# Query/key RMS normalisation in the projection phase: reciprocal root moved to GpSimd as a power, ScalarE square root and VectorE reciprocal removed

A Trainium2 kernel in raw Bass, reviewed for correctness before it was run.

## The reference

~~~python
import numpy as np
import jax
import jax.numpy as jnp
def _softmax(x, axis=-1):
    return jax.nn.softmax(x, axis=axis)
def _gelu(x):
    return jax.nn.gelu(x, approximate=True)
def _silu(x):
    return jax.nn.silu(x)
def _sigmoid(x):
    return jax.nn.sigmoid(x)
def _layernorm(x, axis=-1, eps=1e-05):
    m = jnp.mean(x, axis=axis, keepdims=True)
    v = jnp.var(x, axis=axis, keepdims=True)
    return (x - m) / jnp.sqrt(v + eps)
def _scatter_add(tgt, idx, src, axis=0):
    return tgt.at[idx].add(src)
def _segment_sum(src, seg, n):
    return jax.ops.segment_sum(src, seg, n)
kernel_name = 'mk_recurrent_d2_jaxref_r8_56ee85'
def setup_inputs(seed: int=0):
    np.random.seed(seed)
    _w = jnp.asarray
    def _L0_attn_setup():
        import jax, jax.numpy as jnp
        import numpy as np
        import math
        N_HEAD = 8
        N_EMBD = 128
        HEAD_DIM = N_EMBD // N_HEAD // 2
        LAYER_IDX = 4
        LAMBDA_INIT = 0.8 - 0.6 * math.exp(-0.3 * LAYER_IDX)
        RMS_EPS = float(jnp.finfo(jnp.float32).eps)
        LN_EPS = 1e-05
        def rmsnorm(x):
            return x * jax.lax.rsqrt(jnp.mean(x * x, axis=-1, keepdims=True) + RMS_EPS)
        def layernorm(x):
            mu = jnp.mean(x, axis=-1, keepdims=True)
            var = jnp.mean(jnp.square(x - mu), axis=-1, keepdims=True)
            return (x - mu) * jax.lax.rsqrt(var + LN_EPS)
        def rope_tables(T, dim, dtype):
            inv_freq = 1.0 / 10000.0 ** (np.arange(0, dim, 2, dtype=np.float32) / dim)
            t = np.arange(T, dtype=np.float32)
            freqs = np.outer(t, inv_freq)
            return (jnp.asarray(np.cos(freqs), dtype), jnp.asarray(np.sin(freqs), dtype))
        def apply_rotary(x, cos, sin):
            d = x.shape[-1] // 2
            x1, x2 = (x[..., :d], x[..., d:])
            c = cos[None, :, None, :]
            s = sin[None, :, None, :]
            return jnp.concatenate([x1 * c + x2 * s, -x1 * s + x2 * c], axis=-1)
        key = jax.random.key(seed)
        ks = jax.random.split(key, 9)
        B, T, C = (4, 256, N_EMBD)
        scale = 1.0 / math.sqrt(C)
        return {'x': jax.random.normal(ks[0], (B, T, C), jnp.float32), 'Wq': jax.random.normal(ks[1], (C, C), jnp.float32) * scale, 'Wk': jax.random.normal(ks[2], (C, C), jnp.float32) * scale, 'Wv': jax.random.normal(ks[3], (C, C), jnp.float32) * scale, 'Wproj': jax.random.normal(ks[4], (C, C), jnp.float32) * scale, 'lq1': jax.random.normal(ks[5], (HEAD_DIM,), jnp.float32) * 0.1, 'lk1': jax.random.normal(ks[6], (HEAD_DIM,), jnp.float32) * 0.1, 'lq2': jax.random.normal(ks[7], (HEAD_DIM,), jnp.float32) * 0.1, 'lk2': jax.random.normal(ks[8], (HEAD_DIM,), jnp.float32) * 0.1}
    _L0_attn_in = _L0_attn_setup()
    def _L0_ffn_setup():
        import jax, jax.numpy as jnp
        import numpy as np
        BLOCK = 16
        _GRID = jnp.array([0.0, 0.5, 1.0, 1.5, 2.0, 3.0, 4.0, 6.0], dtype=jnp.float32)
        _MID = jnp.array([0.25, 0.75, 1.25, 1.75, 2.5, 3.5, 5.0], dtype=jnp.float32)
        def fp4_quant_dequant(x):
            shape = x.shape
            xb = x.reshape(shape[:-1] + (shape[-1] // BLOCK, BLOCK))
            scale = jnp.max(jnp.abs(xb), axis=-1, keepdims=True) / 6.0
            scale = jnp.maximum(scale, jnp.float32(1e-12))
            xn = xb / scale
            idx = jnp.searchsorted(_MID, jnp.abs(xn))
            q = _GRID[idx] * jnp.sign(xn) * scale
            return q.reshape(shape)
        def fp4_linear(x, w):
            xq = fp4_quant_dequant(x)
            wq = fp4_quant_dequant(w)
            return jnp.einsum('bsk,nk->bsn', xq, wq)
        key = jax.random.key(seed)
        k1, k2, k3, k4 = jax.random.split(key, 4)
        H, I = (128, 352)
        x = jax.random.normal(k1, (4, 512, H), dtype=jnp.float32)
        w_gate = jax.random.normal(k2, (I, H), dtype=jnp.float32) * 0.02
        w_up = jax.random.normal(k3, (I, H), dtype=jnp.float32) * 0.02
        w_down = jax.random.normal(k4, (H, I), dtype=jnp.float32) * 0.02
        return {'x': x, 'w_gate': w_gate, 'w_up': w_up, 'w_down': w_down}
    _L0_ffn_in = _L0_ffn_setup()
    def _L1_attn_setup():
        import jax, jax.numpy as jnp
        import numpy as np
        NUM_HEADS = 16
        EPS = 1e-12
        def _l2norm(t):
            n = jnp.linalg.norm(t, axis=-1, keepdims=True)
            return t / jnp.maximum(n, EPS)
        key = jax.random.key(seed)
        ks = jax.random.split(key, 5)
        N, C, d = (16, 128, 128)
        x = jax.random.normal(ks[0], (N, C, d), dtype=jnp.float32)
        Wq = jax.random.normal(ks[1], (d, d), dtype=jnp.float32) * 0.02
        Wk = jax.random.normal(ks[2], (d, d), dtype=jnp.float32) * 0.02
        Wv = jax.random.normal(ks[3], (d, d), dtype=jnp.float32) * 0.02
        Wo = jax.random.normal(ks[4], (d, d), dtype=jnp.float32) * 0.02
        norm_const = 0.5 * jnp.ones((1, NUM_HEADS, 1, 1), dtype=jnp.float32)
        return {'x': x, 'Wq': Wq, 'Wk': Wk, 'Wv': Wv, 'Wo': Wo, 'norm_const': norm_const}
    _L1_attn_in = _L1_attn_setup()
    def _L1_ffn_setup():
        import jax, jax.numpy as jnp
        import numpy as np
        TOP_K = 2
        key = jax.random.key(seed)
        k0, k1, k2, k3, k4 = jax.random.split(key, 5)
        B, S, H, I, E = (1, 512, 128, 256, 8)
        hidden_states = jax.random.normal(k0, (B, S, H), dtype=jnp.float32)
        wg = jax.random.normal(k1, (E, H), dtype=jnp.float32) * 0.02
        w1 = jax.random.normal(k2, (E, I, H), dtype=jnp.float32) * 0.02
        w3 = jax.random.normal(k3, (E, I, H), dtype=jnp.float32) * 0.02
        w2 = jax.random.normal(k4, (E, H, I), dtype=jnp.float32) * 0.02
        return {'hidden_states': hidden_states, 'wg': wg, 'w1': w1, 'w3': w3, 'w2': w2}
    _L1_ffn_in = _L1_ffn_setup()
    _d = {'L0_attn_x': _L0_attn_in['x'], 'L0_attn_Wq': _L0_attn_in['Wq'], 'L0_attn_Wk': _L0_attn_in['Wk'], 'L0_attn_Wv': _L0_attn_in['Wv'], 'L0_attn_Wproj': _L0_attn_in['Wproj'], 'L0_attn_lq1': _L0_attn_in['lq1'], 'L0_attn_lk1': _L0_attn_in['lk1'], 'L0_attn_lq2': _L0_attn_in['lq2'], 'L0_attn_lk2': _L0_attn_in['lk2'], 'L0_ffn_w_gate': _L0_ffn_in['w_gate'], 'L0_ffn_w_up': _L0_ffn_in['w_up'], 'L0_ffn_w_down': _L0_ffn_in['w_down'], 'L1_attn_Wq': _L1_attn_in['Wq'], 'L1_attn_Wk': _L1_attn_in['Wk'], 'L1_attn_Wv': _L1_attn_in['Wv'], 'L1_attn_Wo': _L1_attn_in['Wo'], 'L1_attn_norm_const': _L1_attn_in['norm_const'], 'L1_ffn_wg': _L1_ffn_in['wg'], 'L1_ffn_w1': _L1_ffn_in['w1'], 'L1_ffn_w3': _L1_ffn_in['w3'], 'L1_ffn_w2': _L1_ffn_in['w2']}
    _x0 = _d['L0_attn_x']
    _d['L0_attn_x'] = jax.random.normal(jax.random.fold_in(jax.random.key(seed), 1), (4, 1024, 128), dtype=_x0.dtype)
    del _x0
    return _d
def reference(L0_attn_x, L0_attn_Wq, L0_attn_Wk, L0_attn_Wv, L0_attn_Wproj, L0_attn_lq1, L0_attn_lk1, L0_attn_lq2, L0_attn_lk2, L0_ffn_w_gate, L0_ffn_w_up, L0_ffn_w_down, L1_attn_Wq, L1_attn_Wk, L1_attn_Wv, L1_attn_Wo, L1_attn_norm_const, L1_ffn_wg, L1_ffn_w1, L1_ffn_w3, L1_ffn_w2):
    def _L0_attn_ref(x, Wq, Wk, Wv, Wproj, lq1, lk1, lq2, lk2):
        import jax, jax.numpy as jnp
        import numpy as np
        import math
        N_HEAD = 8
        N_EMBD = 128
        HEAD_DIM = N_EMBD // N_HEAD // 2
        LAYER_IDX = 4
        LAMBDA_INIT = 0.8 - 0.6 * math.exp(-0.3 * LAYER_IDX)
        RMS_EPS = float(jnp.finfo(jnp.float32).eps)
        LN_EPS = 1e-05
        def rmsnorm(x):
            return x * jax.lax.rsqrt(jnp.mean(x * x, axis=-1, keepdims=True) + RMS_EPS)
        def layernorm(x):
            mu = jnp.mean(x, axis=-1, keepdims=True)
            var = jnp.mean(jnp.square(x - mu), axis=-1, keepdims=True)
            return (x - mu) * jax.lax.rsqrt(var + LN_EPS)
        def rope_tables(T, dim, dtype):
            inv_freq = 1.0 / 10000.0 ** (np.arange(0, dim, 2, dtype=np.float32) / dim)
            t = np.arange(T, dtype=np.float32)
            freqs = np.outer(t, inv_freq)
            return (jnp.asarray(np.cos(freqs), dtype), jnp.asarray(np.sin(freqs), dtype))
        def apply_rotary(x, cos, sin):
            d = x.shape[-1] // 2
            x1, x2 = (x[..., :d], x[..., d:])
            c = cos[None, :, None, :]
            s = sin[None, :, None, :]
            return jnp.concatenate([x1 * c + x2 * s, -x1 * s + x2 * c], axis=-1)
        B, T, C = x.shape
        H, hd = (N_HEAD, HEAD_DIM)
        q = (x @ Wq.T).reshape(B, T, 2 * H, hd)
        k = (x @ Wk.T).reshape(B, T, 2 * H, hd)
        v = (x @ Wv.T).reshape(B, T, H, 2 * hd)
        cos, sin = rope_tables(T, hd, x.dtype)
        q = apply_rotary(rmsnorm(q), cos, sin)
        k = apply_rotary(rmsnorm(k), cos, sin)
        q = jnp.transpose(q, (0, 2, 1, 3)) * (1.0 / math.sqrt(hd))
        k = jnp.transpose(k, (0, 2, 1, 3))
        v = jnp.transpose(v, (0, 2, 1, 3))
        scores = jnp.einsum('bhqd,bhkd->bhqk', q, k)
        causal = jnp.tril(jnp.ones((T, T), bool))
        scores = jnp.where(causal[None, None], scores, -jnp.inf)
        attn = jax.nn.softmax(scores.astype(jnp.float32), axis=-1).astype(scores.dtype)
        attn = attn.reshape(B, H, 2, T, T)
        lam1 = jnp.exp(jnp.sum(lq1 * lk1))
        lam2 = jnp.exp(jnp.sum(lq2 * lk2))
        lam = lam1 - lam2 + LAMBDA_INIT
        attn = attn[:, :, 0] - lam * attn[:, :, 1]
        out = jnp.einsum('bhqk,bhkd->bhqd', attn, v)
        out = layernorm(out) * (1.0 - LAMBDA_INIT)
        out = jnp.transpose(out, (0, 2, 1, 3)).reshape(B, T, C)
        return out @ Wproj.T
    def _L0_ffn_ref(x, w_gate, w_up, w_down):
        import jax, jax.numpy as jnp
        import numpy as np
        BLOCK = 16
        _GRID = jnp.array([0.0, 0.5, 1.0, 1.5, 2.0, 3.0, 4.0, 6.0], dtype=jnp.float32)
        _MID = jnp.array([0.25, 0.75, 1.25, 1.75, 2.5, 3.5, 5.0], dtype=jnp.float32)
        def fp4_quant_dequant(x):
            shape = x.shape
            xb = x.reshape(shape[:-1] + (shape[-1] // BLOCK, BLOCK))
            scale = jnp.max(jnp.abs(xb), axis=-1, keepdims=True) / 6.0
            scale = jnp.maximum(scale, jnp.float32(1e-12))
            xn = xb / scale
            idx = jnp.searchsorted(_MID, jnp.abs(xn))
            q = _GRID[idx] * jnp.sign(xn) * scale
            return q.reshape(shape)
        def fp4_linear(x, w):
            xq = fp4_quant_dequant(x)
            wq = fp4_quant_dequant(w)
            return jnp.einsum('bsk,nk->bsn', xq, wq)
        gate = fp4_linear(x, w_gate)
        y = fp4_linear(x, w_up)
        h = jax.nn.silu(gate) * y
        return fp4_linear(h, w_down)
    def _L1_attn_ref(x, Wq, Wk, Wv, Wo, norm_const):
        import jax, jax.numpy as jnp
        import numpy as np
        NUM_HEADS = 16
        EPS = 1e-12
        def _l2norm(t):
            n = jnp.linalg.norm(t, axis=-1, keepdims=True)
            return t / jnp.maximum(n, EPS)
        N, C, d = x.shape
        H = NUM_HEADS
        hd = d // H
        def proj(W):
            return (x @ W.T).reshape(N, C, H, hd).transpose(0, 2, 1, 3)
        q = _l2norm(proj(Wq))
        k = _l2norm(proj(Wk))
        v = proj(Wv)
        v = v / jnp.power(jnp.float32(C), jax.nn.sigmoid(norm_const))
        kv = jnp.einsum('nhcd,nhce->nhde', k, v)
        attn = jnp.einsum('nhcd,nhde->nhce', q, kv)
        out = attn.transpose(0, 2, 1, 3).reshape(N, C, d)
        return out @ Wo.T
    def _L1_ffn_ref(hidden_states, wg, w1, w3, w2):
        import jax, jax.numpy as jnp
        import numpy as np
        TOP_K = 2
        orig_shape = hidden_states.shape
        H = orig_shape[-1]
        E = wg.shape[0]
        x = hidden_states.reshape(-1, H)
        router_logits = x @ wg.T
        probs = jax.nn.softmax(router_logits, axis=-1)
        topk_w, topk_idx = jax.lax.top_k(probs, TOP_K)
        topk_w = topk_w / jnp.sum(topk_w, axis=-1, keepdims=True)
        expert_w = jnp.sum(jax.nn.one_hot(topk_idx, E, dtype=x.dtype) * topk_w[..., None], axis=1)
        h1 = jnp.einsum('th,eih->tei', x, w1)
        h3 = jnp.einsum('th,eih->tei', x, w3)
        y = jnp.einsum('tei,ehi->teh', jax.nn.silu(h1) * h3, w2)
        out = jnp.einsum('te,teh->th', expert_w, y)
        return out.reshape(orig_shape)
    x = L0_attn_x
    xn = _layernorm(x, axis=-1)
    s = _L0_attn_ref(xn, L0_attn_Wq, L0_attn_Wk, L0_attn_Wv, L0_attn_Wproj, L0_attn_lq1, L0_attn_lk1, L0_attn_lq2, L0_attn_lk2)
    g = _silu(_L0_ffn_ref(xn, L0_ffn_w_gate, L0_ffn_w_up, L0_ffn_w_down))
    x = x + s * g
    xn = _layernorm(x, axis=-1)
    s = _L1_attn_ref(xn, L1_attn_Wq, L1_attn_Wk, L1_attn_Wv, L1_attn_Wo, L1_attn_norm_const)
    g = _silu(_L1_ffn_ref(xn, L1_ffn_wg, L1_ffn_w1, L1_ffn_w3, L1_ffn_w2))
    x = x + s * g
    return x
_drawn_inputs = setup_inputs
def setup_inputs(seed=0):
    import zlib
    import numpy as np
    out = dict(_drawn_inputs(seed))
    spreads = {'L1_attn_norm_const': (0.5, 0.6)}
    factors = {'L0_attn_Wq': 8.0,
     'L0_attn_Wk': 8.0,
     'L0_attn_Wv': 8.0,
     'L0_attn_Wproj': 8.0,
     'L0_attn_lq1': 8.0,
     'L0_attn_lk1': 8.0,
     'L0_attn_lq2': 8.0,
     'L0_attn_lk2': 8.0,
     'L0_ffn_w_gate': 8.0,
     'L0_ffn_w_up': 8.0,
     'L0_ffn_w_down': 8.0,
     'L1_attn_Wq': 8.0,
     'L1_attn_Wk': 8.0,
     'L1_attn_Wv': 8.0,
     'L1_attn_Wo': 8.0,
     'L1_ffn_wg': 8.0,
     'L1_ffn_w1': 8.0,
     'L1_ffn_w3': 8.0,
     'L1_ffn_w2': 8.0}
    for name, (base, spread) in spreads.items():
        noise = np.random.default_rng([zlib.crc32(name.encode()), seed]).standard_normal(out[name].shape)
        drawn = base * np.exp(spread * noise) if base else spread * noise
        out[name] = jnp.asarray(drawn.astype(out[name].dtype))
    for name, factor in factors.items():
        out[name] = (out[name] * factor).astype(out[name].dtype)
    return out
~~~

## The kernel before

This version passed the check below.

Parts that the change does not touch are left out, as marked.

~~~python
import math
from contextlib import ExitStack, contextmanager
import numpy as np
import concourse.bass as bass
from concourse import mybir
F32 = mybir.dt.float32
F16 = mybir.dt.float16
U32 = mybir.dt.uint32
ALU = mybir.AluOpType
ACT = mybir.ActivationFunctionType
AX = mybir.AxisListType
ds = bass.ds
P = 128
BATCH, T, C = 4, 1024, 128
TILES = BATCH * T // P
GT = 4
GROUPS = TILES // GT
GN = GT * P
HEADS0 = 8
SUB = 2 * HEADS0
HD = 8
QUADS = 4
RB = P // QUADS
KB = T // P
QC = 512
NQC = T // QC
INNER = 352
BLK = 16
ICH = [(0, 128), (128, 128), (256, 96)]
HEADS1 = 16
EXPERTS, EI = 8, 256
SETS, SET = 2, BATCH // 2
SLOTS = (SET * 2 * T + EXPERTS * (P - 1)) // P
ROW = C + 1
BODY = 6
TRIO = BODY // 2
BODIES = SETS * SLOTS // BODY
SPARE = BODY * P
ROUND_MAGIC = 1.5 * 2.0 ** 23
LAMBDA_INIT = 0.8 - 0.6 * math.exp(-0.3 * 4)
RMS_EPS = float(np.finfo(np.float32).eps)
LN_EPS = 1e-5
FP4_MAGIC = 2.0 ** 22
FP4_SHRINK = 1.0 - 2.0 ** -22
MAGNITUDE_BITS = 0x7FFFFFFF
# ... lines 46 to 56 left out
def phase(nc, label):
    sems = []
    with ExitStack() as ctx:
        def sb(name, cols, dt=F32):
            return ctx.enter_context(nc.sbuf_tensor(f"{label}_{name}", [P, cols], dt))[:, :]
        def bank(name, banks=1, dt=F32):
            return ctx.enter_context(nc.psum_tensor(f"{label}_{name}", [P, banks * (512 if dt == F32 else 1024)], dt))[:, :]
        def sem(name):
            sems.append(nc.alloc_semaphore(name=f"{label}_{name}"))
# ... lines 66 to 69 left out
def setup_phase(nc, io, m):
    with phase(nc, "setup") as (sb, bank, sem), ExitStack() as ctx:
# ... lines 72 to 108 left out
        def _(act):
# ... lines 110 to 119 left out
            act.wait_ge(small_in, 16 * 6)
            nc.scalar.activation(nexp, ncst, ACT.Exp, scale=-1.0).then_inc(act_small, 1)
            act.wait_ge(norm_step, 2)
            nc.scalar.activation(ndiv, nsig, ACT.Exp, scale=-math.log(T)).then_inc(act_small, 1)
            act.wait_ge(x_in, 16 * BATCH)
        @block.gpsimd
        def _(pool):
            nc.gpsimd.memset(m.ident, 0.0).then_inc(const_made, 1)
            nc.gpsimd.memset(m.block_mask, 1.0).then_inc(const_made, 1)
            pool.wait_ge(const_made, 2)
            nc.gpsimd.affine_select(out=m.ident, in_=m.ident, compare_op=ALU.not_equal, fill=1.0, base=0,
                                    pattern=[[-1, P]], channel_multiplier=1).then_inc(ident_made, 1)
            heads = m.block_mask.rearrange("p (h d) -> p h d", d=HD)
            nc.gpsimd.affine_select(out=heads, in_=heads, compare_op=ALU.is_ge, fill=0.0, base=0,
                                    pattern=[[-HD, HEADS1], [0, HD]], channel_multiplier=1).then_inc(const_made, 1)
            pool.wait_ge(const_made, 3)
            nc.gpsimd.affine_select(out=heads, in_=heads, compare_op=ALU.is_ge, fill=0.0, base=HD - 1,
                                    pattern=[[HD, HEADS1], [0, HD]], channel_multiplier=-1).then_inc(const_made, 1)
        @block.vector
        def _(dve):
            nc.vector.memset(fp4_nat, 0.0).then_inc(zeroed, 1)
            nc.vector.memset(m.eps_ln, LN_EPS)
            nc.vector.memset(m.eps_rms, RMS_EPS)
            nc.vector.memset(m.eps_head, LN_EPS / (1.0 - LAMBDA_INIT) ** 2)
            nc.vector.memset(m.lam, 1.0).then_inc(lam_step, 1)
# ... lines 145 to 159 left out
            dve.wait_ge(norm_step, 1)
            nc.vector.reciprocal(nsig, nexp).then_inc(norm_step, 1)
            dve.wait_ge(w_in, 16 * 15)
            src = fp4_nat.rearrange("p (b k) -> p b k", k=BLK)
# ... lines 164 to 167 left out
            then(nc.vector.tensor_scalar(fscale, amax, 1.0 / 6.0, 1e-12, ALU.mult, ALU.max), 3)
            then(nc.vector.reciprocal(fratio, fscale), 4)
            ratios = fq.rearrange("p (b k) -> p b k", k=BLK)
            then(nc.vector.scalar_tensor_tensor(out=ratios, in0=src, scalar=FP4_SHRINK, in1=bcast(fratio, 2, BLK),
# ... lines 172 to 201 left out
                for src, rows, cols in job:
                    last = nc.tensor.transpose(turn[j % 4][0:cols, at:at + rows], src, m.ident[0:rows, 0:rows])
                    at += rows
                last.then_inc(turned, 1)
def project_phase(nc, io, m):
    with phase(nc, "project") as (sb, bank, sem), ExitStack() as ctx:
        HQK = 2 * SUB
        stats, moments = sb("stats", GT * 6), sb("moments", GT * 2)
        sdev, rstd, pad = sb("sdev", GT), sb("rstd", GT), sb("pad", 1)
        xn = [sb(f"xn{i}", GN) for i in range(2)]
        xn_t = [sb(f"xn_t{i}", GN) for i in range(2)]
        sq = sb("qk_square", GT * HQK * HD)
        ssum, sroot, rrms = sb("qk_sum", GT * HQK), sb("qk_root", GT * HQK), sb("qk_rrms", GT * HQK)
        qkn = sb("qk_normed", GT * HQK * HD)
        qcos, qsin = sb("qk_cos", GT * HQK * HD), sb("qk_sin", GT * HQK * HD)
        rot = [sb(f"rotated_{n}", GT * SUB * HD) for n in "qk"]
        parts = [[sb(f"parts_{n}{i}", GT * SUB * RB, F16) for n in "qk"] for i in range(2)]
        ps_xt = bank("ps_xt")
        ps_qkv = bank("ps_qkv", 4)
        ps_turn = [bank(f"ps_turn{i}", 1, F16) for i in range(2)]
        normed, x_turned, xt_kept = sem("normed"), sem("x_turned"), sem("xt_kept")
        xn_saved = [sem(f"xn_saved{i}") for i in range(2)]
        stat_made, mom_made, sdev_made, rstd_made = (sem(n) for n in ("stat_made", "mom_made", "sdev_made", "rstd_made"))
        qkv_made, squared, v_kept = sem("qkv_made"), sem("squared"), sem("v_kept")
        summed, rooted, rrms_made, qk_normed = (sem(n) for n in ("summed", "rooted", "rrms_made", "qk_normed"))
        cos_made, sin_made = sem("cos_made"), sem("sin_made")
        rotated, q_high, k_high, q_low, k_low = (sem(n) for n in ("rotated", "q_high", "k_high", "q_low", "k_low"))
        qk_turned = [sem(f"qk_turned{i}") for i in range(QUADS)]
        qk_kept = [sem(f"qk_kept{i}") for i in range(QUADS)]
        qkv4 = ps_qkv.rearrange("p (t c) -> p t c", c=512)
        qk_psum = qkv4[:, :, 0:2 * C].rearrange("p t (h d) -> p t h d", d=HD)
        part = [[x.rearrange("p (h s d) -> p h s d", s=4, d=HD) for x in pair] for pair in parts]
        rot_h = [x.rearrange("p (h d) -> p h d", d=HD) for x in rot]
        def rope(half, at):
            r = m.rope[:, half * GT * HD:(half + 1) * GT * HD].rearrange("p (t k) -> p t k", k=HD)
            return bcast(r[:, :, at:at + HD // 2], 2, 2 * HQK)
        def halves(x):
            return x.rearrange("p (t n d) -> p t n d", t=GT, d=HD // 2)
        def run(eng, body):
            def turn(u, odd, inner=False):
                body(*[(u + d, (odd + d) % 2) if inner or 0 <= u + d < GROUPS else None for d in (2, 1, 0, -1)])
            for u in range(-2, 1):
                turn(u, u % 2)
            with eng.Fori(0, GROUPS // 2 - 2) as it:
                turn(2 * it + 1, 1, True)
                turn(2 * it + 2, 0, True)
            for u in range(GROUPS - 3, GROUPS + 1):
                turn(u, u % 2)
        block = ctx.enter_context(nc.Block())
        @block.vector
        def _(dve):
            def body(a, b, c, d):
                if c:
                    g, odd = c
                    dve.wait_ge(qk_normed, g + 1)
                    nc.vector.tensor_tensor(halves(qcos), halves(qkn), rope(odd, 0), ALU.mult).then_inc(cos_made, 1)
                if a:
                    g, odd = a
                    once(dve, normed, g)
                    for j in range(GT):
                        ins = nc.vector.bn_stats(stats[:, 6 * j:6 * j + 6], m.x[:, ds(g * GN + j * P, P)])
                    ins.then_inc(stat_made, 1)
                    dve.wait_ge(stat_made, g + 1)
                    nc.vector.memset(pad, 0.0)
                    for j in range(GT):
                        ins = nc.vector.bn_aggr(moments[:, 2 * j:2 * j + 2], stats[:, 6 * j:6 * j + 6])
                    ins.then_inc(mom_made, 1)
                if c:
                    g, odd = c
                    dve.wait_ge(cos_made, g + 1)
                    dve.wait_ge(sin_made, g + 1)
                    once(dve, k_low, g)
                    cs = qcos.rearrange("p (t w h s d) -> p t w h s d", t=GT, w=2, s=2, d=HD // 2)
                    sn = qsin.rearrange("p (t w h s d) -> p t w h s d", t=GT, w=2, s=2, d=HD // 2)
                    for w in range(2):
                        r = rot[w].rearrange("p (t h s d) -> p t h s d", t=GT, s=2, d=HD // 2)
                        nc.vector.tensor_tensor(r[:, :, :, 0], cs[:, :, w, :, 0], sn[:, :, w, :, 1], ALU.add)
                        ins = nc.vector.tensor_tensor(r[:, :, :, 1], cs[:, :, w, :, 1], sn[:, :, w, :, 0], ALU.subtract)
                    ins.then_inc(rotated, 1)
                if b:
                    g, odd = b
                    dve.wait_ge(squared, g + 1)
                    nc.vector.tensor_reduce(ssum, sq.rearrange("p (n d) -> p n d", d=HD), AX.X, ALU.add).then_inc(summed, 1)
                if c:
                    g, odd = c
                    dve.wait_ge(q_high, g + 1)
                    nc.vector.tensor_tensor(part[odd][0][:, :, 2:4], bcast(rot_h[0], 2, 2), part[odd][0][:, :, 0:2],
                                            ALU.subtract).then_inc(q_low, 1)
                if b:
                    g, odd = b
                    dve.wait_ge(rooted, g + 1)
                    nc.vector.reciprocal(rrms, sroot).then_inc(rrms_made, 1)
                    dve.wait_ge(rrms_made, g + 1)
                    dve.wait_ge(v_kept, g + 1)
                    nc.vector.tensor_tensor(qkn.rearrange("p (t h d) -> p t h d", t=GT, d=HD), qk_psum,
                                            bcast(rrms.rearrange("p (t h) -> p t h", t=GT), 3, HD),
                                            ALU.mult).then_inc(qk_normed, 1)
                if a:
                    g, odd = a
                    dve.wait_ge(sdev_made, g + 1)
                    nc.vector.reciprocal(rstd, sdev).then_inc(rstd_made, 1)
                    dve.wait_ge(rstd_made, g + 1)
                    once(dve, xn_saved[odd], (g - odd) * 8)
                    once(dve, x_turned, g - 1)
                    for j in range(GT):
                        ins = nc.vector.tensor_scalar(xn[odd][:, j * P:(j + 1) * P], m.x[:, ds(g * GN + j * P, P)],
                                                      moments[:, 2 * j:2 * j + 1], rstd[:, j:j + 1], ALU.subtract, ALU.mult)
                    ins.then_inc(normed, 1)
            run(dve, body)
        @block.sync
        def _(sp):
            with sp.Fori(0, GROUPS // 2) as it:
                for half in range(2):
                    sp.wait_ge(normed, 2 * it + half + 1)
                    sp.dma_start(m.xn[:, ds((2 * it + half) * GN, GN)], xn[half]).then_inc(xn_saved[half], 16)
            for half in range(2):
                sp.wait_ge(xn_saved[half], 16 * GROUPS // 2)
        @block.gpsimd
        def _(pool):
            def body(a, b, c, d):
                if c:
                    g, odd = c
                    pool.wait_ge(qk_normed, g + 1)
                    nc.gpsimd.tensor_tensor(halves(qsin), halves(qkn), rope(odd, HD // 2), ALU.mult).then_inc(sin_made, 1)
                    pool.wait_ge(k_high, g + 1)
                    nc.gpsimd.tensor_tensor(part[odd][1][:, :, 1::2], bcast(rot_h[1], 2, 2), part[odd][1][:, :, 0::2],
                                            ALU.subtract).then_inc(k_low, 1)
            run(pool, body)
        @block.scalar
        def _(act):
            def keep(group, q):
                g, odd = group
                act.wait_ge(qk_turned[q], g + 1)
                dst = m.qk[:, ds((g - odd) * (QUADS * T) + q * 2 * T, 2 * T)].rearrange("p (w n) -> p w n", w=2)
                nc.scalar.activation(dst[:, :, odd * GN:(odd + 1) * GN], ps_turn[q % 2].rearrange("p (w n) -> p w n", w=2),
                                     ACT.Copy).then_inc(qk_kept[q], 1)
            def body(a, b, c, d):
                if a:
                    g, odd = a
                    act.wait_ge(mom_made, g + 1)
                    nc.scalar.activation(sdev, moments.rearrange("p (t k) -> p t k", k=2)[:, :, 1], ACT.Sqrt,
                                         bias=m.eps_ln[:, 0:1]).then_inc(sdev_made, 1)
                if b:
                    g, odd = b
                    act.wait_ge(qkv_made, g + 1)
                    nc.scalar.activation(sq.rearrange("p (t c) -> p t c", t=GT), qkv4[:, :, 0:2 * C],
                                         ACT.Square).then_inc(squared, 1)
                    dst = m.v[:, ds((g - odd) * (T // 2), T)].rearrange("p (q t d) -> p t q d", q=QUADS, d=RB)
                    nc.scalar.activation(dst[:, odd * GT:(odd + 1) * GT],
                                         qkv4[:, :, 2 * C:3 * C].rearrange("p t (q d) -> p t q d", d=RB),
                                         ACT.Copy).then_inc(v_kept, 1)
                if d:
                    keep(d, 0)
                if c:
                    g, odd = c
                    act.wait_ge(rotated, g + 1)
                    nc.scalar.activation(part[odd][0][:, :, 0:2], bcast(rot_h[0], 2, 2), ACT.Copy).then_inc(q_high, 1)
                if b:
                    g, odd = b
                    act.wait_ge(summed, g + 1)
                    nc.scalar.activation(sroot, ssum, ACT.Sqrt, bias=m.eps_rms[:, 0:1], scale=1.0 / HD).then_inc(rooted, 1)
                if c:
                    g, odd = c
                    nc.scalar.activation(part[odd][1][:, :, 0::2], bcast(rot_h[1], 2, 2), ACT.Copy).then_inc(k_high, 1)
                if d:
                    for q in range(1, QUADS):
                        keep(d, q)
                if a:
                    g, odd = a
                    act.wait_ge(x_turned, g + 1)
                    nc.scalar.activation(xn_t[odd], ps_xt, ACT.Copy).then_inc(xt_kept, 1)
            run(act, body)
        @block.tensor
        def _(pe):
            def body(a, b, c, d):
                if b:
                    g, odd = b
                    pe.wait_ge(xt_kept, g + 1)
                    once(pe, qk_normed, g)
                    once(pe, v_kept, g)
                    for j in range(GT):
                        ins = nc.tensor.matmul(qkv4[:, j, 0:3 * C], xn_t[odd][:, j * P:(j + 1) * P],
                                               m.att_w[:, 0:3 * C], start=True, stop=True)
                    ins.then_inc(qkv_made, 1)
                if d:
                    g, odd = d
                    pe.wait_ge(q_low, g + 1)
                    pe.wait_ge(k_low, g + 1)
                    for q in range(QUADS):
                        if q >= 2:
                            pe.wait_ge(qk_kept[q - 2], g + 1)
                        else:
                            once(pe, qk_kept[q + 2], g)
                        for w in range(2):
                            for j in range(GT):
                                src = parts[odd][w][:, j * SUB * RB + q * P:j * SUB * RB + (q + 1) * P]
                                ins = nc.tensor.transpose(ps_turn[q % 2][:, w * GN + j * P:w * GN + (j + 1) * P], src, m.ident16)
                        ins.then_inc(qk_turned[q], 1)
                if a:
                    g, odd = a
                    pe.wait_ge(normed, g + 1)
                    once(pe, xt_kept, g)
                    for j in range(GT):
                        ins = nc.tensor.transpose(ps_xt[:, j * P:(j + 1) * P], xn[odd][:, j * P:(j + 1) * P], m.ident)
                    ins.then_inc(x_turned, 1)
            run(pe, body)
def chunk_blocks():
    return [(qc, j, max(0, j * P - qc * QC), j * P >= qc * QC)
            for qc in range(NQC) for j in range((qc + 1) * QC // P)]
BLOCKS = chunk_blocks()
NB = len(BLOCKS)
NS = 2 * NB
LAST = [max(n for n, blk in enumerate(BLOCKS) if blk[0] == qc) for qc in range(NQC)]
QT = QC // P
def fp4_part(nc, dve, part, src, buf, out, floor, steps, count):
    amax, scale, inverse, power = buf
    blocks = src.rearrange("p (b k) -> p b k", k=BLK)
    outb = out.rearrange("p (b k) -> p b k", k=BLK)
    if part == 0:
        nc.vector.tensor_reduce(amax, blocks, AX.X, ALU.max, apply_absolute_value=True).then_inc(steps[0], 1)
        dve.wait_ge(steps[0], count)
        nc.vector.tensor_scalar(scale, amax, 1.0 / 6.0, floor, ALU.mult, ALU.max).then_inc(steps[1], 1)
        dve.wait_ge(steps[1], count)
        return nc.vector.reciprocal(inverse, scale).then_inc(steps[2], 1)
    if part == 1:
        dve.wait_ge(steps[2], count)
        return nc.vector.scalar_tensor_tensor(out=outb, in0=blocks, scalar=FP4_SHRINK, in1=bcast(inverse, 2, BLK),
                                              op0=ALU.mult, op1=ALU.mult).then_inc(steps[3], 1)
    if part == 2:
        dve.wait_ge(steps[3], count)
        nc.vector.tensor_scalar(power.bitcast(U32), out.bitcast(U32), MAGNITUDE_BITS, None, ALU.bitwise_and).then_inc(steps[4], 1)
        dve.wait_ge(steps[4], count)
        nc.vector.tensor_scalar(power, power, 1.5, FP4_MAGIC, ALU.max, ALU.mult).then_inc(steps[5], 1)
        dve.wait_ge(steps[5], count)
        return nc.vector.tensor_tensor(out, out, power, ALU.add).then_inc(steps[6], 1)
    dve.wait_ge(steps[6], count)
    nc.vector.tensor_tensor(out, out, power, ALU.subtract).then_inc(steps[7], 1)
    dve.wait_ge(steps[7], count)
    return nc.vector.tensor_tensor(outb, outb, bcast(scale, 2, BLK), ALU.mult)
def attention_phase(nc, io, m):
    with phase(nc, "attend") as (sb, bank, sem), ExitStack() as ctx:
        ITER = BATCH * QUADS // 2
        STEPS = 2 * NS
        LATE = STEPS + 24
        PROBS = 8
        qk_slot = [sb(f"qk_slot{i}", 2 * T, F16) for i in range(2)]
        v_slot = [sb(f"v_slot{i}", KB * 2 * RB) for i in range(2)]
        prob = [sb(f"prob{i}", 2 * QC) for i in range(PROBS)]
        o_t = [sb(f"o_t{i}", QC) for i in range(2)]
        rden, o_part = sb("rden", QT * QUADS), sb("o_part", QT * QUADS * 2 * HD)
        xq = sb("xq", GN)
        x_buf = [sb(f"xq_{n}", GN // BLK) for n in ("amax", "scale", "inverse")] + [sb("xq_power", GN)]
        xq_t = [sb(f"xq_t{i}", P) for i in range(2)]
        th, h, hq = sb("gate_tanh", INNER), sb("hidden", INNER), sb("hq", INNER)
        h_buf = [sb(f"hq_{n}", INNER // BLK) for n in ("amax", "scale", "inverse")] + [sb("hq_power", INNER)]
        hq_t = sb("hq_t", 3 * P)
        ty, causal = sb("down_tanh", P), sb("causal", P)
# ... lines 459 to 500 left out
        def _(sp):
# ... lines 502 to 520 left out
            sp.wait_ge(w_in, 16 * 5)
        @block.gpsimd
        def _(pool):
            def stage_v(w, slot):
                src = m.v[:, ds(w * KB * RB, KB * RB)].rearrange("p (j h d) -> p j h d", h=2, d=2 * HD)
                nc.gpsimd.tensor_copy(v4[slot][:, :, :, 0:2 * HD], src).then_inc(v_staged[slot], 1)
            def mask(w, n):
                for head in range(2):
                    pool.wait_ge(exp_made[2 * n + head], w + 1)
                    part = prob2[(2 * n + head) % PROBS][:, :, 0:P]
                    nc.gpsimd.tensor_tensor(part, part, bcast(causal, 1, 2), ALU.mult).then_inc(masked[n], 1)
            def quad(w, slot, last=False):
                for n, (qc, _, _, edge) in enumerate(BLOCKS):
# ... lines 534 to 536 left out
                    if edge:
                        mask(w, n)
            nc.gpsimd.memset(zeros, 0.0).then_inc(zero_made, 1)
            for slot in range(2):
                nc.gpsimd.memset(v_slot[slot], 0.0).then_inc(v_blank, 1)
            nc.gpsimd.memset(causal, 1.0).then_inc(v_blank, 1)
            pool.wait_ge(v_blank, 3)
            nc.gpsimd.affine_select(out=causal, in_=causal, compare_op=ALU.is_ge, fill=0.0, base=0,
                                    pattern=[[1, P]], channel_multiplier=-1).then_inc(v_blank, 1)
            for slot in range(2):
                nc.gpsimd.memset(v4[slot][:, :, :, 2 * HD:2 * HD + 1], 1.0).then_inc(v_blank, 1)
            pool.wait_ge(v_blank, 6)
            stage_v(0, 0)
# ... lines 550 to 557 left out
        def _(act):
            def place(it, n):
                if n < STEPS:
# ... lines 561 to 568 left out
                    nc.scalar.activation(prob2[k % PROBS][:, :, 0:cols], s2[k % 2][:, :, 0:cols], ACT.Exp,
                                         scale=HD ** -0.5).then_inc(exp_made[k], 1)
                if (i := tile_at(n, 19)) is not None:
                    act.wait_ge(gate_made, 4 * it + i + 1)
                    nc.scalar.activation(th, ps_gate[:, 0:INNER], ACT.Tanh, scale=0.5).then_inc(th_made, 1)
                if (i := tile_at(n, 35)) is not None:
                    act.wait_ge(down_made, 4 * it + i + 1)
                    nc.scalar.activation(ty, ps_x[:, 0:P], ACT.Tanh, scale=0.25).then_inc(ty_made, 1)
            run(act, place)
        @block.vector
        def _(dve):
# ... lines 580 to 583 left out
            def join_o(w, qc):
                maps = ps_x.rearrange("p (q d) -> p q d", d=RB)
                dve.wait_ge(o_turned[qc], w + 1)
                nc.vector.reciprocal(rden, maps[:, :, 2 * HD]).then_inc(den_made[qc], 1)
                dve.wait_ge(den_made[qc], w + 1)
                nc.vector.tensor_tensor(rden, rden, m.lam, ALU.mult).then_inc(den_lam[qc], 1)
# ... lines 590 to 710 left out
ROUTE_STEPS = 21
# ... lines 712 to 717 left out
def linear_phase(nc, io, m):
    with phase(nc, "linear") as (sb, bank, sem), ExitStack() as ctx:
        TB = T // P
        HT = 2
        PARTS = TB // HT
        NH = TB * HEADS0
# ... lines 724 to 734 left out
        LG, SG, TS = TB * EXPERTS, SET * TB * EXPERTS, SET * TB
# ... lines 736 to 748 left out
        w2_loaded, w_turned, w_kept = sem("w2_loaded"), sem("w_turned"), sem("w_kept")
        hsum_made, centred, squared, hvar_made, hdev_made, hrstd_made, head_normed = (sem(n) for n in (
            "hsum_made", "centred", "squared", "hvar_made", "hdev_made", "hrstd_made", "head_normed"))
        y_turned, yt_kept, proj_made, gated, x1_made = (sem(n) for n in (
            "y_turned", "yt_kept", "proj_made", "gated", "x1_made"))
# ... lines 754 to 804 left out
        def _(dve):
# ... lines 806 to 811 left out
            def head_var(u):
                dve.wait_ge(squared, u + 1)
                nc.vector.tensor_reduce(hvar, heads(sq), AX.X, ALU.add).then_inc(hvar_made, 1)
            def head_norm(u):
                dve.wait_ge(hdev_made, u + 1)
                nc.vector.reciprocal(hrstd, hdev).then_inc(hrstd_made, 1)
                dve.wait_ge(hrstd_made, u + 1)
                once(dve, y_turned, u)
# ... lines 820 to 838 left out
            def norm(u):
                dve.wait_ge(sdev_made, u + 1)
                nc.vector.reciprocal(rstd, sdev).then_inc(rstd_made, 1)
                dve.wait_ge(rstd_made, u + 1)
                for j in range(TB):
# ... lines 844 to 869 left out
            def norm_qk(u, part):
                dve.wait_ge(nroot_made[part], u + 1)
                nc.vector.tensor_scalar(nroot, nroot, 1e-12, None, ALU.max).then_inc(nmax_made[part], 1)
                dve.wait_ge(nmax_made[part], u + 1)
                nc.vector.reciprocal(nrec, nroot).then_inc(nrec_made[part], 1)
                dve.wait_ge(nrec_made[part], u + 1)
                dve.wait_ge(v_kept[part], u + 1)
# ... lines 877 to 957 left out
            spell_bodies()
        @block.gpsimd
        def _(pool):
            def add_x(u):
                pool.wait_ge(gated, u + 1)
                nc.gpsimd.tensor_tensor(batch(m.x, u), batch(m.x, u), prod, ALU.add).then_inc(x1_made, 1)
            def scatter(u):
                pool.wait_ge(row_copied, 16 * u + 16)
# ... lines 966 to 968 left out
            for c in range(2):
                nc.gpsimd.iota(m.rows[c].bitcast(U32).rearrange("p (t c) -> p t c", c=ROW)[:, :, C], pattern=[[2 * P, TILES]],
                               base=SPARE + c * P, channel_multiplier=1).then_inc(row_marked, 1)
            nc.gpsimd.memset(before, 1.0).then_inc(const_made, 1)
            nc.gpsimd.memset(earlier, 1.0).then_inc(const_made, 1)
            nc.gpsimd.iota(tile_no.rearrange("p (j e) -> p j e", e=EXPERTS), pattern=[[1, SLOTS], [0, EXPERTS]], base=0,
                           channel_multiplier=0)
            pool.wait_ge(const_made, 3)
            nc.gpsimd.affine_select(out=before, in_=before, compare_op=ALU.is_ge, fill=0.0, base=-1,
                                    pattern=[[1, P]], channel_multiplier=-1).then_inc(const_made, 1)
            grid8 = earlier.rearrange("p (a b) -> p a b", b=EXPERTS)
            nc.gpsimd.affine_select(out=grid8, in_=grid8, compare_op=ALU.is_ge, fill=0.0, base=-1,
                                    pattern=[[1, EXPERTS], [-1, EXPERTS]], channel_multiplier=0).then_inc(const_made, 1)
            def turn(u, heads=True, tokens=True, result=True):
# ... lines 983 to 991 left out
        def _(act):
            def square_heads(u):
                act.wait_ge(centred, u + 1)
                nc.scalar.activation(sq, xc, ACT.Square).then_inc(squared, 1)
            def head_dev(u):
                act.wait_ge(hvar_made, u + 1)
                nc.scalar.activation(hdev, hvar, ACT.Sqrt, bias=m.eps_head[:, 0:1],
                                     scale=1.0 / (2 * HD * (1.0 - LAMBDA_INIT) ** 2)).then_inc(hdev_made, 1)
            def keep_y(u):
                act.wait_ge(y_turned, u + 1)
                nc.scalar.activation(y_t, ps_f, ACT.Copy).then_inc(yt_kept, 1)
            def dev(u):
                act.wait_ge(mom_made, u + 1)
                nc.scalar.activation(sdev, moments.rearrange("p (t k) -> p t k", k=2)[:, :, 1], ACT.Sqrt,
                                     bias=m.eps_ln[:, 0:1]).then_inc(sdev_made, 1)
            def keep_x(u):
                act.wait_ge(x_turned, u + 1)
                nc.scalar.activation(xt, ps_f, ACT.Copy).then_inc(xt_kept, 1)
            def square_qk(u, part):
# ... lines 1011 to 1015 left out
                nc.scalar.activation(qk_sq.rearrange("p (t c) -> p t c", t=HT), bank_pair(part)[:, :, 0:2 * C],
                                     ACT.Square).then_inc(qk_squared[part], 1)
                nc.scalar.activation(v[:, part * HT * P:(part + 1) * HT * P].rearrange("p (t c) -> p t c", t=HT),
                                     bank_pair(part)[:, :, 2 * C:3 * C], ACT.Copy).then_inc(v_kept[part], 1)
            def root_qk(u, part):
                act.wait_ge(nsum_made[part], u + 1)
                nc.scalar.activation(nroot, nsum, ACT.Sqrt).then_inc(nroot_made[part], 1)
            def keep_q(u):
                act.wait_ge(q_turned, u + 1)
# ... lines 1025 to 1168 left out
def expert_phase(nc, io, out, m):
    with phase(nc, "expert") as (sb, bank, sem), ExitStack() as ctx:
        SB = BODY
        TT = 4
        HANDS = SET * T // P // TT
        READY = -(-SLOTS // SB) + 1
        EARLY = 4
# ... lines 1176 to 1193 left out
        goal_kept, goal_set, y_sent = ([sem(f"{n}{i}") for i in range(2)] for n in ("goal_kept", "goal_set", "y_sent"))
        y_loaded, weighed1, weighed2, summed, ty_made, gated, scaled, res_made, stored = (
            [sem(f"{n}{k}") for k in range(HANDS)] for n in (
                "y_loaded", "weighed1_", "weighed2_", "summed", "ty_made", "gated", "scaled", "res_made", "stored"))
        send_go = sem("send_go")
        slot_v = m.slots.rearrange("(n j p) c -> n p j c", j=TRIO, p=P)
# ... lines 1200 to 1204 left out
        FIRST_SENT = (-(-SLOTS // TRIO) + 1) // 2, -(-SLOTS // TRIO) // 2
# ... lines 1206 to 1221 left out
        def _(sp):
# ... lines 1223 to 1232 left out
            def load_y(k, n):
                once(sp, summed[k], n)
                sp.dma_start(by_tile(y_in[k]), y_v[:, ds(2 * first_tile(k, n), 2 * TT)]).then_inc(y_loaded[k], 16)
            def store(k, n):
                sp.wait_ge(res_made[k], n + 1)
                sp.dma_start(out_v[:, ds(first_tile(k, n), TT)], by_tile(res[k])).then_inc(stored[k], 16)
            SECOND = SLOTS // SB
# ... lines 1240 to 1269 left out
            for k, n in last_hands:
                sp.wait_ge(y_loaded[k], 16 * n + 16)
                sp.wait_ge(stored[k], 16 * n + 16)
        @block.gpsimd
        def _(pool):
            def send(b, i):
                pool.wait_ge(goal_kept[i], b + 1)
                once(pool, y_sent[i], 16 * TRIO * b)
                pool.sem_inc(send_go, 1)
                nc.gpsimd.tensor_copy(goal_now[i], goal[:, ds(BODY * b + TRIO * i, TRIO)]).then_inc(goal_set[i], 1)
                pool.wait_ge(goal_set[i], b + 1)
                for j in range(TRIO):
# ... lines 1282 to 1285 left out
            def weigh_first(k, n):
                pool.wait_ge(weigh, 4)
                pool.wait_ge(y_loaded[k], 16 * n + 16)
                nc.gpsimd.tensor_tensor(choice(k, 0), choice(k, 0), bcast(tiles_of(w_1, k, n), 2, C), ALU.mult).then_inc(weighed1[k], 1)
            def add_x(k, n):
                pool.wait_ge(scaled[k], n + 1)
                nc.gpsimd.tensor_tensor(res[k], res[k], m.x[:, ds(first_tile(k, n) * P, TT * P)], ALU.add).then_inc(res_made[k], 1)
            nc.gpsimd.iota(spare, pattern=[[P, BODY]], base=0, channel_multiplier=1).then_inc(spare_made, 1)
            later = range(SET * T // P, TILES)
            for b in range(EARLY):
# ... lines 1296 to 1314 left out
        def _(dve):
# ... lines 1316 to 1332 left out
            def weighted_sum(k, n):
# ... lines 1334 to 1336 left out
                dve.wait_ge(weighed2[k], n + 1)
                nc.vector.tensor_tensor(by_tile(y_sum[k]), choice(k, 0), choice(k, 1), ALU.add).then_inc(summed[k], 1)
            def finish(k, n):
                dve.wait_ge(ty_made[k], n + 1)
# ... lines 1341 to 1370 left out
            dve.wait_ge(weigh, 2)
            nc.vector.reciprocal(w_1, w_1).then_inc(weigh, 1)
            dve.wait_ge(weigh, 3)
            nc.vector.tensor_tensor(w_2, gap_exp, w_1, ALU.mult).then_inc(weigh, 1)
# ... lines 1375 to 1378 left out
        def _(act):
# ... lines 1380 to 1385 left out
            def gate(k, n):
                act.wait_ge(summed[k], n + 1)
                nc.scalar.activation(ty[k], y_sum[k], ACT.Tanh, scale=0.25).then_inc(ty_made[k], 1)
            def pairs(b, first=False, last=False, tok=None):
                for s in range(SB):
                    act.wait_ge(h_made[s], b + 1)
                    nc.scalar.activation(th[s % 3], ps_h[s % 3][:, 0:EI], ACT.Tanh, scale=0.5).then_inc(th_made[s], 1)
                    if s + 2 < SB:
                        keep_x(b, s + 2)
# ... lines 1395 to 1474 left out
def build(nc, io, out):
    with ExitStack() as ctx:
        def sb(name, cols, dt=F32, ctx=ctx):
            return ctx.enter_context(nc.sbuf_tensor(name, [P, cols], dt))[:, :]
        m = Memory()
        m.slots = nc.dram_tensor("slots", (SETS * SLOTS * P, ROW), F32, kind="Internal").ap()
        m.outputs = nc.dram_tensor("expert_outputs", (SPARE + 2 * BATCH * T, C), F32, kind="Internal").ap()
        m.x, m.xn, m.v = (sb(n, BATCH * T) for n in ("x", "xn_all", "v_all"))
        m.att_w = sb("att_w", 8 * P)
        m.ident, m.block_mask = sb("ident", P), sb("block_mask", P)
        m.eps_ln, m.eps_rms, m.eps_head = sb("eps_ln", 1), sb("eps_rms", 1), sb("eps_head", 1)
        m.w13_in, m.wg_in = sb("w13_in", EXPERTS * 2 * EI), sb("router_in", P)
        with ExitStack() as layer0:
# ... lines 1488 to 1502 left out
_INS = ["L0_attn_x", "L0_attn_Wq", "L0_attn_Wk", "L0_attn_Wv", "L0_attn_Wproj", "L0_attn_lq1", "L0_attn_lk1",
# ... lines 1504 to 1509 left out
def kernel(**inputs):
# ... lines 1511 to 1517 left out
    for name, a in arrays.items():
        io[name] = nc.dram_tensor(name, a.shape, F32, kind="ExternalInput").ap()
    out = nc.dram_tensor("out", (BATCH, T, C), F32, kind="ExternalOutput").ap()
# ... lines 1521 to 1523 left out
~~~

## The change

The projection phase normalises each query and key head by its reciprocal root mean square. The change folds the 1/HD mean into the ScalarE `Square` through its input scale, so that `ssum` holds the mean square directly. GpSimd then raises `ssum` to the power -0.5, using a tile of exponents filled once before the loop. This takes a `Sqrt` activation off ScalarE and a reciprocal off VectorE, and it drops an epsilon that is far below the data.

~~~diff
--- before.py
+++ after.py
@@ -288,10 +288,8 @@
                     nc.vector.tensor_tensor(part[odd][0][:, :, 2:4], bcast(rot_h[0], 2, 2), part[odd][0][:, :, 0:2],
                                             ALU.subtract).then_inc(q_low, 1)
                 if b:
                     g, odd = b
-                    dve.wait_ge(rooted, g + 1)
-                    nc.vector.reciprocal(rrms, sroot).then_inc(rrms_made, 1)
                     dve.wait_ge(rrms_made, g + 1)
                     dve.wait_ge(v_kept, g + 1)
                     nc.vector.tensor_tensor(qkn.rearrange("p (t h d) -> p t h d", t=GT, d=HD), qk_psum,
                                             bcast(rrms.rearrange("p (t h) -> p t h", t=GT), 3, HD),
@@ -322,11 +320,19 @@
                 if c:
                     g, odd = c
                     pool.wait_ge(qk_normed, g + 1)
                     nc.gpsimd.tensor_tensor(halves(qsin), halves(qkn), rope(odd, HD // 2), ALU.mult).then_inc(sin_made, 1)
+                if b:
+                    g, odd = b
+                    pool.wait_ge(summed, g + 1)
+                    nc.gpsimd.tensor_tensor(rrms, ssum, sroot, ALU.pow).then_inc(rrms_made, 1)
+                if c:
+                    g, odd = c
                     pool.wait_ge(k_high, g + 1)
                     nc.gpsimd.tensor_tensor(part[odd][1][:, :, 1::2], bcast(rot_h[1], 2, 2), part[odd][1][:, :, 0::2],
                                             ALU.subtract).then_inc(k_low, 1)
+            nc.gpsimd.memset(sroot, -0.5).then_inc(rooted, 1)
+            pool.wait_ge(rooted, 1)
             run(pool, body)
         @block.scalar
         def _(act):
             def keep(group, q):
@@ -344,9 +350,9 @@
                 if b:
                     g, odd = b
                     act.wait_ge(qkv_made, g + 1)
                     nc.scalar.activation(sq.rearrange("p (t c) -> p t c", t=GT), qkv4[:, :, 0:2 * C],
-                                         ACT.Square).then_inc(squared, 1)
+                                         ACT.Square, scale=HD ** -0.5).then_inc(squared, 1)
                     dst = m.v[:, ds((g - odd) * (T // 2), T)].rearrange("p (q t d) -> p t q d", q=QUADS, d=RB)
                     nc.scalar.activation(dst[:, odd * GT:(odd + 1) * GT],
                                          qkv4[:, :, 2 * C:3 * C].rearrange("p t (q d) -> p t q d", d=RB),
                                          ACT.Copy).then_inc(v_kept, 1)
@@ -355,12 +361,8 @@
                 if c:
                     g, odd = c
                     act.wait_ge(rotated, g + 1)
                     nc.scalar.activation(part[odd][0][:, :, 0:2], bcast(rot_h[0], 2, 2), ACT.Copy).then_inc(q_high, 1)
-                if b:
-                    g, odd = b
-                    act.wait_ge(summed, g + 1)
-                    nc.scalar.activation(sroot, ssum, ACT.Sqrt, bias=m.eps_rms[:, 0:1], scale=1.0 / HD).then_inc(rooted, 1)
                 if c:
                     g, odd = c
                     nc.scalar.activation(part[odd][1][:, :, 0::2], bcast(rot_h[1], 2, 2), ACT.Copy).then_inc(k_high, 1)
                 if d:
~~~

## The check

The check is the build for the chip, then a run in the instruction-level simulator with its race detector on. The run must end, and the outputs must be finite and agree with the reference within bounds. The ways it can end:

A. it passes
B. a data race: two accesses to the same memory (SBUF, PSUM or DRAM) that nothing orders, a PSUM bank conflict among them
C. a semaphore race: a wait that different increments can meet, or an increment or clear that is not ordered with a wait and can change what the wait sees
D. deadlock or hang: instructions wait on each other for ever, whether the build finds the cycle, the simulator stops, or the run times out
E. NaN or inf turns up in an output or on the way
F. wrong values: finite, but they differ from the reference by more than the check allows
G. a read of memory that was never written or still holds another tile's data, or an access out of bounds
H. the build refuses the kernel: no space, an operand or instruction that the hardware rules do not allow, or a check of the builder such as low-precision accumulation
I. the chip stops the program with an error

## The review, before the run

**`rrms`.** GpSimd now writes it and VectorE reads it in the `qkn` multiply.
- Read after write: `dve.wait_ge(rrms_made, g + 1)` is kept, and the only increment is on the `pow`, one per group.
- Overwrite: the `pow` for group b must follow the multiply for b-1. In the same trip c = b-1, and Pool has already passed `pool.wait_ge(qk_normed, g + 1)` for c. That is completion of the multiply for b-1. Group 0 has no earlier reader. Safe.

**`ssum`.** VectorE writes it and GpSimd reads it after `pool.wait_ge(summed, g + 1)`. The next `tensor_reduce` comes a trip later, after VectorE waited on `rrms_made` for the previous group, so the read has finished. Safe.

**`sq`.** This is the subtle one, because ScalarE lost its wait on `summed`, the direct guard against overwriting `sq` during the reduce. A longer chain remains.
- `Square` for b+1 waits on `qkv_made` ≥ b+2.
- That matmul follows `once(pe, qk_normed, g)` with g = b+1, so the multiply for b is done.
- That multiply waited on `rrms_made` for b, which Pool raised after `summed` for b. Ordered.

**`sroot`.** It is filled once by `nc.gpsimd.memset(sroot, -0.5).then_inc(rooted, 1)`, followed by `pool.wait_ge(rooted, 1)`. The wait is needed on the same engine and is present. `rooted` has one increment and one waiter. The memset now runs at phase start, perhaps over bytes from the setup phase, but `attention_phase` also opens its Pool block with memsets under the same `phase` helper.

**Other orderings that used the removed waits.**
- VectorE's wait on `rooted` also implied `q_high` for c and `v_kept` for b. VectorE still waits on both by name.
- ScalarE's later writes to `part` rest on `rotated` and `qk_turned`, neither of which changed, and its writes to `m.v` go to different columns in every group.
- PSUM sharing of `ps_qkv` still goes `v_kept`, then the VectorE multiply, then `qk_normed`, then PE.

**Deadlock.** Pool's order is `qsin` for c, `pow` for b, `k_low` for c.
- `summed` for b needs VectorE past `rotated` for c, which needs `sin_made` for c, already issued by Pool.
- It also needs `squared` for b, which ScalarE issues before waiting on `rotated`.
- `k_high` for c does not depend on the `pow`, so `k_low` follows.
- VectorE's wait on `rrms_made` comes after `q_low`, and no producer of `summed` waits on this trip's `k_low`.
- Trip u=-1 has only a and b: the `pow` waits for `summed` ≥ 1, which VectorE reaches. Trip u=GROUPS-1 has only c and d, with no `pow`. Counts reach GROUPS on both sides.

**Shapes and initialisation.** `ssum`, `sroot` and `rrms` are all [128, GT*HQK] = [128, 128] fp32 in SBUF. The reduce fills every column of `ssum`, and the memset every column of `sroot`. Nothing on GpSimd touches PSUM, the restriction the Trainium skill's PSUM page sets.

**Numerics.** Scale 8^-0.5 inside `Square` gives x²/8, and eight of them sum to the mean. Dropping RMS_EPS = 1.2e-7 is harmless. With Wq and Wk scaled by 8/sqrt(128), heads have variance near 64. The smallest mean square over 131072 heads is of order 1, so the base is positive and the epsilon changes nothing visible. A last-bit change could flip a near-tied expert choice, but at relative size 1e-7 over 4096 tokens that is unlikely.

**Least trusted.** `nc.gpsimd.tensor_tensor(rrms, ssum, sroot, ALU.pow)`. No other visible line uses `pow`, and nothing shown proves the build accepts it on this engine. Spending a whole exponent tile instead of a scalar operand suggests that the author chose the two-tensor form because it is the legal one. Operands are plain fp32 SBUF tiles starting on partition 0.

A 0.77, B 0.04, C 0.01, D 0.02, E 0.02, F 0.04, G 0.01, H 0.08, I 0.01

Forecast: A

## The result

The version passed the check.

## An earlier try

An earlier version of this change failed with a data race:

~~~text
RaceCondition: Single-core race (core 0)
READ(project_qk_root) without proper synchronization with prior op WRITE(project_qk_root) which is Pool instruction #11, but this READ is only synchronized with Pool instructions through #10.
Prior Instruction I-526 :  PL Memset out=[dt.float32@project_qk_root_set:[[128, 128], [1, 128]]] mode=Const constant=3204448256 
Current Instruction I-528 :  PL TensorTensor wait:S[project_summed]>=1 out=[dt.float32@project_qk_rrms_set:[[128, 128], [1, 128]]] in=[dt.float32@project_qk_sum_set:[[128, 128], [1, 128]], dt.float32@project_qk_root_set:[[128, 128], [1, 128]]] op=AluOpType.pow  update:S[project_rrms_made]++1
~~~

From that version to this one:

~~~diff
--- before.py
+++ after.py
@@ -324,19 +324,20 @@
                 if b:
                     g, odd = b
                     pool.wait_ge(summed, g + 1)
                     nc.gpsimd.tensor_tensor(rrms, ssum, sroot, ALU.pow).then_inc(rrms_made, 1)
                 if c:
                     g, odd = c
                     pool.wait_ge(k_high, g + 1)
                     nc.gpsimd.tensor_tensor(part[odd][1][:, :, 1::2], bcast(rot_h[1], 2, 2), part[odd][1][:, :, 0::2],
                                             ALU.subtract).then_inc(k_low, 1)
-            nc.gpsimd.memset(sroot, -0.5)
+            nc.gpsimd.memset(sroot, -0.5).then_inc(rooted, 1)
+            pool.wait_ge(rooted, 1)
             run(pool, body)
         @block.scalar
         def _(act):
             def keep(group, q):
                 g, odd = group
                 act.wait_ge(qk_turned[q], g + 1)
                 dst = m.qk[:, ds((g - odd) * (QUADS * T) + q * 2 * T, 2 * T)].rearrange("p (w n) -> p w n", w=2)
                 nc.scalar.activation(dst[:, :, odd * GN:(odd + 1) * GN], ps_turn[q % 2].rearrange("p (w n) -> p w n", w=2),
                                      ACT.Copy).then_inc(qk_kept[q], 1)
~~~

## Which parts matter

Each of these was run through the same check:

- the change without its part at lines 292 to 293 (from `dve.wait_ge(rooted, g + 1)`) of the kernel before: failed with a data race ("RaceCondition: Single-core race (core 0) / WRITE(project_qk_rrms) without proper synchronization with prior op WRITE(project_qk_rrms) which is DVE instruction #55, but this WRITE is only synchronized with DVE instructions through #54. / Prior Instruction I-241 : DVE Reciprocal wait:S[project_rooted]>=1 out=[dt.float32@project_qk_rrms_set:[[128, 128], [1, 128]]] in=[dt.float32@project_qk_root_set:[[128, 128], [1, 128]]]  update:S[project_rrms_made]++1")
- the change without its part at lines 326 to 326 (from `pool.wait_ge(k_high, g + 1)`) of the kernel before: deadlocked ("DeadlockException: Deadlock detected! / simulate(): machine quiescent with 14 timeline(s) still parked — deadlock: /   core 0 I-241: parked on SemWait { wait: SyncWait { sync_type: semaphore, id: 114, ant_name: Some("project_rrms_made"), wait_mode: sem_ge_imm, wait_value: Some(1), wait_reg: None }, receive_overhead_ns: 11 }")
- the change without its part at lines 329 to 329 (from `run(pool, body)`) of the kernel before: read memory that it had not written, or went out of bounds ("RuntimeError: Attempt to read data for sbuf tensor project_qk_root (id: 50) accessed memory that's potentially conflicting with /   - setup_fp4_power (line 61, ")

## Why

The change moves the writer of `rrms` to another engine and gives `sroot` a new role as a constant tile of exponents. Three places carry the risk.

**Fill of `sroot`, then the `pow`.** Both run on GpSimd. The read is ordered by `nc.gpsimd.memset(sroot, -0.5).then_inc(rooted, 1)` and `pool.wait_ge(rooted, 1)` before `run(pool, body)`. One wait covers every trip, because no printed line of the phase lowers `rooted` or rewrites the tile.

The earlier try had the memset without the increment and the wait. It failed with a race on `project_qk_root`: the memset is Pool instruction #11, and the `pow` was ordered with Pool only through #10. Its printed wait, `project_summed` ≥ 1, says nothing about the memset. The printed constant 3204448256 is 0xBF000000, the bits of -0.5.

Without the fill, the run stopped on a read of `project_qk_root`, whose bytes conflict with `setup_fp4_power`. The slot therefore still belonged to a tile of the setup phase, and the memset is what makes it readable.

**Single writer of `rrms`.** The VectorE lines `dve.wait_ge(rooted, g + 1)` and the `reciprocal` had to go. With them kept, the run failed on two unordered writes of `project_qk_rrms`. The prior one was the VectorE reciprocal waiting for `rooted` ≥ 1, that is g = 0, which the memset's single increment satisfies. The message omits the current instruction; the `pow` is the only other writer in the printed code.

Behind that race, `rooted` would have stopped at 1 while VectorE asked for 2 (not run).

**Signal for `rrms`.** In code order the waiter is `dve.wait_ge(rrms_made, g + 1)` in VectorE's branch b. The holder is the `pow` in Pool's branch b, between `qsin` and `k_low`. With the `pow` left out, nothing increments `rrms_made`, and the run parked on `rrms_made` ≥ 1, group 0. That is a missing increment, not a cycle.

**Reuse of buffers.** These follow from reading, and the pass agrees.
- `rrms`: in a trip with b = c + 1, Pool has passed `pool.wait_ge(qk_normed, g + 1)` for c, so the previous multiply has finished reading.
- `ssum`: VectorE waits on `rrms_made` for one group before it reduces the next.
- `sq`: ScalarE no longer waits on `summed`. The order now runs from the reduce to `summed`, the `pow`, `rrms_made`, the multiply, `qk_normed`, the PE's `once(pe, qk_normed, g)`, `qkv_made` and the next `Square`. A second order leads from VectorE's wait on `rrms_made` through `normed`, `x_turned` and `xt_kept` to the same matmul.

**No cycle on Pool.** The `pow` for b stands after `qsin` for c, which VectorE needs before it can reach the reduce for b. Placing the `pow` ahead of `qsin` would have Pool wait for `summed` while VectorE waits for `sin_made` (not run).

**Numbers.** `scale=HD ** -0.5` inside `Square` gives x²/8, so eight terms sum to the mean, as `scale=1.0 / HD` gave before. Omitting that scale would leave q and k each too small by √8 (not run). The dropped epsilon is about 1.2e-7 against mean squares of order 1 or more, by estimate.

**Not settled.** The evidence shows neither how close the outputs came to the bound nor how the `pow` rounds. An all-zero head would now raise zero to a negative power; these inputs did not do that visibly.

## On a chip

The pass leaves open the accuracy and speed of `ALU.pow` on GpSimd silicon; nothing shown measures either. The Trainium skill's GPSIMD page describes stale reads between consecutive Pool instructions when a different core wrote the partitions, while this `pow` reads with each core only the 16 partitions that core filled, so whether the chip needs the added wait is also open; with the wait in place the question does not arise.

## The review in hindsight

The forecast was right. The deciding step was on `sroot`: "The wait is needed on the same engine and is present." The earlier try, which lacked exactly that pair, failed with the race this sentence guards against. The review also saw that the memset might run over bytes from the setup phase; the run without the fill names `setup_fp4_power`.

The best piece of tracing was `sq`. The review noticed that removing the `Sqrt` also removed ScalarE's direct wait on `summed`, and rebuilt the order through `qk_normed` and `qkv_made` instead of assuming it. The deadlock walk placed the `pow` after `qsin`, which is the order that avoids the cycle, and before `k_low`.

Two steps rested on less than a line of code. "Spending a whole exponent tile instead of a scalar operand suggests that the author chose the two-tensor form because it is the legal one" is a guess about a motive, not evidence that the build accepts the instruction. "A last-bit change" assumes that the `pow` is accurate to about 1e-7, which nothing printed supports. Both turned out harmless, and the 0.08 on H was a fair price for the first.

## What to carry to other kernels

When a value moves to another engine, check three things: the old writer is gone, the new writer raises the semaphore the reader waits on, and every buffer that the deleted waits protected indirectly still has a chain of its own. A constant tile filled and used on the same engine still needed a completion increment and a wait to pass the race detector here. A tile allocated inside a phase that becomes a constant must be filled in that phase, since its bytes may still belong to a tile of an earlier one.
